# A change to a kernel

A Trainium2 kernel in raw Bass. Each change is traced through the code before it is run; then its result is given, and at the end why.

## The inputs

From the reference program:

~~~python
kernel_name = 'mk_vit_tower_cls_d1_tok_img1024_r4_c0a0ec'
~~~

The reference program's inputs, by name, type and shape:

~~~text
x: float32 [128, 3, 64, 64]
cls_tok: float32 [1, 1, 256]
L0_tok_W: float32 [256, 768]
L0_tok_b: float32 [256]
L0_tok_pos_emb: float32 [16, 256]
L0_attn_wq: float32 [256, 256]
L0_attn_wk_a: float32 [64, 256]
L0_attn_wk_b: float32 [256, 64]
L0_attn_wv_a: float32 [64, 256]
L0_attn_wv_b: float32 [256, 64]
L0_attn_wo: float32 [256, 256]
L0_ffn_Wq: float32 [256, 1024]
L0_ffn_bq: float32 [1024]
L0_ffn_Wk: float32 [256, 1024]
L0_ffn_bk: float32 [1024]
L0_ffn_Wv: float32 [256, 1024]
L0_ffn_bv: float32 [1024]
L0_ffn_Wr: float32 [256, 16]
L0_ffn_br: float32 [16]
L0_ffn_Wo: float32 [256, 256]
L0_ffn_bo: float32 [256]
~~~

## The kernel

This version passes the check below. Parts that the changes do not touch are left out, as marked.

~~~python
from contextlib import ExitStack
import concourse.bass as bass
from concourse import mybir
ALU = mybir.AluOpType
ACT = mybir.ActivationFunctionType
AX_X = mybir.AxisListType.X
F32 = mybir.dt.float32
F16 = mybir.dt.float16
I32 = mybir.dt.int32
P = 128
B = 128
D = 256
KT = D // P
NPATCH = 16
NTOK = NPATCH + 1
PDIM = 768
PKT = PDIM // P
NH1, HD1 = 16, 16
NE, HD2 = 16, 64
NSLOT = 4
EPS = 1e-5
BANK = 512
QROW = 32
IPG = P // QROW
NGRP = B // IPG
CHUNKS = [[0]] + [[4 * c + 1 + i for i in range(4)] for c in range(NPATCH // 4)]
UG = 2
UI = UG * IPG
NU = NGRP // UG
HH = NH1 // 2
ROWH = HH * NTOK
TP = 8
TU = 8
PU = TP * TU
GU = PU // IPG
NV = -(-(B * NSLOT + NE * (TP - 1)) // TP // TU)
NTILE = NV * TU
NPAIR = NTILE * TP
XS, WS = 16.0, 64.0
CONSTS = {}
_at = 0
CST_FIRST = 0
for _name, _n in (("ident", P), ("own_head", HH), ("even", 1), ("odd", 1), ("eps", 1), ("eps_scaled", 1), ("cos", D), ("sin", D),
                  ("before", P), ("one", P), ("tri", NE * NE), ("tile_starts", B // TP), ("pair", NPAIR),
# ... lines 45 to 47 left out
    if _name == "sin":
        CST_FIRST = _at
NCONST = _at
def free(ap, *dims):
    return bass.AP(ap.tensor, ap.offset, [tuple(ap.ap[0])] + [tuple(d) for d in dims])
def flat(ap):
    return ap.rearrange("p a b -> p (a b)")
def build(nc, a, out, pair_rows):
    with ExitStack() as ctx:
        def sb(name, cols, dt=F32):
            return ctx.enter_context(nc.sbuf_tensor(name, [P, cols], dt))
        def sem(name):
            return ctx.enter_context(nc.semaphore(name))
# ... lines 61 to 63 left out
        v1 = r1[:, 4 * UI * ROWH:].rearrange("p (g d) -> p g d", g=NGRP)
# ... lines 65 to 82 left out
        qr = r3[:, 0:2 * B * NTOK].rearrange("p (f n) -> p f n", f=2)
        oT = qr
        kr = r3[:, 4352:8704].rearrange("p (f n) -> p f n", f=2)
        lat = r3[:, 8704:8704 + B * QROW]
# ... lines 87 to 100 left out
        wq_all = sb("wq", KT * 2 * D)[:, :]
        wq = wq_all.rearrange("p (k t d) -> p k t d", k=KT, t=2)
        wo2x = wq_all[:, 0:KT * D].bitcast(F16).rearrange("p (x k d) -> p x k d", x=2, k=KT)
        wlat = sb("wlat", KT * P)[:, :].rearrange("p (k d) -> p k d", k=KT)
        wk = sb("wk", 2 * D)[:, :].rearrange("p (t d) -> p t d", t=2)
        wv = sb("wv", D)
# ... lines 107 to 126 left out
        ps = ctx.enter_context(nc.psum_tensor("ps", [P, 8 * BANK], F32))
        def bank(i, lo=0, hi=BANK):
            return ps[:, i * BANK + lo:i * BANK + hi]
        def const(name):
            lo, hi = CONSTS[name]
            return cst[:, lo:hi]
# ... lines 133 to 139 left out
        embedded = sem("embedded")
# ... lines 141 to 149 left out
        rotated = sem("rotated")
        proj_in = sem("proj_in")
        proj_act = sem("proj_act")
        proj_dve = sem("proj_dve")
        lat_in = sem("lat_in")
        lat_ready = sem("lat_ready")
        v_in = sem("v_in")
        v_act = sem("v_act")
        v_dve = sem("v_dve")
# ... lines 159 to 224 left out
        wo2_split = sem("wo2_split")
        wo2_done = sem("wo2_done")
        y_ready = sem("y_ready")
        stored = sem("stored")
        def turned_pairs(c):
            return sum(-(-len(x) // 2) for x in CHUNKS[:c + 1])
        NPROJ = 4 * len(CHUNKS)
        HALF_PROJ = NPROJ // 2
        def pair_rows_of(v):
            return pair_rows[v * PU:(v + 1) * PU, :].rearrange("(g j) (q d) -> j q g d", j=IPG, q=NTOK)
        def fill_bank(at):
            return at % 4 if at < NFILL else at % 2
        def turn_bank(k, i):
            return i % 2 if k else i
        def turned_heads(k, i, x):
            lo, n = P * BATCHES[i][0], P * len(BATCHES[i])
            return ogT1[:, i % 2, x, 0:n] if k else ogT0[:, x, lo:lo + n]
        BATCHES = [list(range(n, min(n + 4, NTOK))) for n in range(0, NTOK, 4)]
        WO_BANKS = 6
        OG_FIRST = 4
        NFILL = 9
        FILL_ACT = [0, 2, 4, 6, 8]
        FILL_DVE = [1, 3, 5, 7]
        QK_ROUNDS = [range(0, 3), range(3, 6), range(6, TU)]
        TCOL = TP * NTOK
        block = ctx.enter_context(nc.Block())
        @block.sync
        def _(sp):
            def load(name, dst, src):
                sp.dma_start(dst, src).then_inc(ld[name], 16)
            load("cls", h[:, 0, :], a["cls"].partition_broadcast(P))
            load("tokw", tokw, a["tokw"])
            def patches(i):
                load(f"x0_{i}", xT[:, 0, :, P * i:P * i + P], a["x"][0, :, :, P * i:P * i + P])
            patches(0)
            load("tokb", tokb[:, :], a["tokb"].partition_broadcast(P))
            load("pos0", h[:, 1:5, :], a["pos"][0:4].partition_broadcast(P))
            patches(1)
            load("cst", cst[:, 0:CST_FIRST], a["cst"][:, 0:CST_FIRST])
            load("wq", wq, a["wq"])
            patches(2)
            patches(3)
            load("wlat", wlat, a["wlat"])
            load("wk", wk, a["wk"])
            load("x1", xT[:, 1], a["x"][1])
            load("pos1", h[:, 5:, :], a["pos"][4:].partition_broadcast(P))
            load("cst_rest", cst[:, CST_FIRST:], a["cst"][:, CST_FIRST:])
            for c in range(2, 4):
                load(f"x{c}", xT[:, c], a["x"][c])
            load("wv", wv[:, :], a["wv"])
            load("wo1", wo1, a["wo1"])
            load("wo2", wo2, a["wo2"])
            load("wr", wr, a["wr"])
            load("bo", bo[:, :], a["bo"].partition_broadcast(P))
            sp.wait_ge(lat_in, len(CHUNKS))
            sp.wait_ge(proj_in, NPROJ)
            for s in range(4):
                load(f"w{s}", wst[:, s, :], a["w"][s])
            for s in range(2):
                sp.wait_ge(w_low, s + 1)
                load(f"w{4 + s}", wst[:, s, :], a["w"][4 + s])
            for v in range(NV):
                sp.wait_ge(o2_ready, v + 1)
                for j in range(IPG if v < NV - 1 else IPG // 2):
                    sp.dma_start(pair_rows_of(v)[j], o2[QROW * j:QROW * j + NTOK, v % 2])\
                        .then_inc(o2_stored[v % 2], 16)
            STORES = ((0, 4), (4, 8), (8, 12), (12, 15), (15, 17))
            for lo, hi in STORES:
                sp.wait_ge(y_ready, hi)
                sp.dma_start(out[:, lo:hi, :], h[:, lo:hi, :]).then_inc(stored, 16)
            sp.wait_ge(stored, 16 * len(STORES))
        @block.gpsimd
        def _(pool):
            pool.memset(lat, 0.0).then_inc(lat_clear, 1)
            pool.wait_ge(ld["tokb"], 16)
            pool.wait_ge(ld["pos0"], 16)
            def bias(n):
                pool.tensor_tensor(h[:, n, :], h[:, n, :], tokb[:, :], ALU.add).then_inc(hb_ready, 1)
            def rotate(w, i):
                pool.tensor_tensor(w[:, 0, :], w[:, 0, :], const("cos"), ALU.mult).then_inc(turning, 1)
                pool.tensor_tensor(w[:, 1, :], w[:, 1, :], const("sin"), ALU.mult).then_inc(turning, 1)
                pool.wait_ge(turning, 2 * i + 2)
                pool.tensor_tensor(w[:, 0, :], w[:, 0, :], w[:, 1, :], ALU.add).then_inc(rotated, 1)
            for n in CHUNKS[1]:
                bias(n)
            pool.wait_ge(ld["cst"], 16)
            pool.wait_ge(ld["wq"], 16)
            for k in range(KT):
                rotate(wq[:, k], k)
            pool.wait_ge(ld["wk"], 16)
            rotate(wk, KT)
            pool.wait_ge(ld["pos1"], 16)
# ... lines 317 to 319 left out
            def expand(u):
                if u >= 2:
                    pool.wait_ge(s_done, u - 1)
                pool.tensor_tensor(
                    free(kx[:, u % 2, 0, :], (ROWH, UI), (NTOK, HH), (1, NTOK)),
                    free(kr[:, 0, UI * NTOK * u:], (NTOK, UI), (0, HH), (1, NTOK)),
                    free(const("own_head"), (0, UI), (1, HH), (0, NTOK)), ALU.mult).then_inc(kx0_ready, 1)
            def normalise(u):
                pool.wait_ge(rinv_ready, u + 1)
                pool.tensor_tensor(p1[:, u % 2, :, 0:NTOK], p1[:, u % 2, :, 0:NTOK],
                                   free(rinv[:, u % 2, :], (1, 32), (0, NTOK)), ALU.mult).then_inc(norm_done, 1)
            pool.wait_ge(proj_act, HALF_PROJ)
            pool.wait_ge(proj_dve, HALF_PROJ)
            pool.wait_ge(embedded, NPATCH)
            expand(0)
            expand(1)
# ... lines 336 to 339 left out
            def low_half(n):
                pool.wait_ge(xh_ready, n + 1)
                pool.tensor_tensor(xl[:, n, :], xs[:, n % 2, :], xh[:, n, :], ALU.subtract).then_inc(xl_ready, 1)
# ... lines 343 to 345 left out
            for u in range(2):
                pool.memset(free(xg[:, u, 0, NTOK:], (QROW, 2 * KT * PU), (1, 1)), 0.0).then_inc(xg_clear, 1)
                pool.memset(free(xg32[:, u, NTOK // 2 + 1:], (QROW // 2, 2 * KT * PU), (1, QROW // 2 - NTOK // 2 - 1)),
                            0.0).then_inc(xg_clear, 1)
# ... lines 350 to 360 left out
        @block.scalar
        def _(act):
            def turned(c, k):
                i = (turned_pairs(c - 1) if c else 0) + k
                act.wait_ge(xn_turned, i + 1)
                if c >= 2:
                    act.wait_ge(proj_in, 4 * (c - 2) + 2)
                    act.wait_ge(lat_in, c - 1)
                n = min(2, len(CHUNKS[c]) - 2 * k) * P
                nc.scalar.activation(free(xnT[:, c % 2, 0, 2 * P * k:], (512, KT), (1, n)),
                                     free(bank(2 + k), (256, KT), (1, n)), ACT.Copy).then_inc(xnT_ready, 1)
            def project_out(r):
                act.wait_ge(proj_in, r + 1)
                chunk = CHUNKS[r // 4]
                nc.scalar.activation(free((qr if r % 4 < 2 else kr)[:, r % 2, chunk[0]:], (1, len(chunk)), (NTOK, B)),
                                     free(bank(4 + r % 4), (P, len(chunk)), (1, P)), ACT.Copy).then_inc(proj_act, 1)
            act.wait_ge(ld["cst"], 16)
            act.wait_ge(lat_clear, 1)
            def deviation(n):
                act.wait_ge(mv_ready, n + 1)
                nc.scalar.activation(sd[:, n:n + 1], mv[:, n, 1:2], ACT.Sqrt, bias=const("eps")).then_inc(sd_ready, 1)
            def latents_out(c):
                chunk = CHUNKS[c]
                act.wait_ge(lat_in, c + 1)
                for g in range(UG):
                    nc.scalar.activation(
                        free(lat[:, chunk[0] + P * g:], (1, len(chunk)), (QROW * UI, NU), (QROW, IPG)),
                        free(bank(2, g), (P, len(chunk)), (UI, NU), (UG, IPG)), ACT.Copy).then_inc(lat_ready, 1)
            deviation(0)
            for c in range(1, len(CHUNKS) + 1):
                positions = CHUNKS[c] if c < len(CHUNKS) else []
                for n in positions[:3]:
                    deviation(n)
                    if n == positions[0] and c >= 2:
                        project_out(4 * (c - 2) + 2)
                for k in range(-(-len(CHUNKS[c - 1]) // 2)):
                    turned(c - 1, k)
                for n in positions[3:]:
                    deviation(n)
                if not positions:
                    project_out(4 * (c - 2) + 2)
                project_out(4 * (c - 1))
                latents_out(c - 1)
            project_out(4 * (len(CHUNKS) - 1) + 2)
            def v1_out(r):
                act.wait_ge(v_in, r + 1)
                nc.scalar.activation(free(v1[:, 2 * r, :], (1, BANK)), bank(4 + r % 4), ACT.Copy).then_inc(v_act, 1)
            def expand(u):
                if u >= 2:
                    act.wait_ge(s_done, u - 1)
                for e in range(HH):
                    lo = CONSTS["own_head"][0] + e
                    nc.scalar.activation(free(kx[:, u % 2, 1, e * NTOK:], (ROWH, UI), (1, NTOK)),
                                         free(kr[:, 1, UI * NTOK * u:], (NTOK, UI), (1, NTOK)), ACT.Copy,
                                         scale=cst[:, lo:lo + 1]).then_inc(kx1_ready, 1)
            act.wait_ge(proj_act, HALF_PROJ)
            act.wait_ge(proj_dve, HALF_PROJ)
            act.wait_ge(embedded, NPATCH)
            v1_out(0)
            expand(0)
            for r in (2, 4, 6):
                v1_out(r)
            expand(1)
            v1_out(8)
            v1_out(10)
            def odd_heads(u):
                act.wait_ge(pv_done, IPG * (u + 1))
                if u >= 1:
                    act.wait_ge(oT_ready, 2 * u)
                nc.scalar.activation(free(odd_part[:, 0, :], (136, 2), (NTOK, UI), (1, NTOK)),
                                     free(bank(4 + 2 * (u % 2), NTOK), (2 * NTOK, 2), (P, UI), (1, NTOK)),
                                     ACT.Copy, scale=const("odd")).then_inc(odd_ready, 1)
            def split_high(s):
                act.wait_ge(ld[f"w{s}"], 16)
                dst = free(wh[:, s // 2, NE // 2 * (s % 2), :] if s < 4 else wb[:, NE // 2 * (s - 4), :], (1, 1536))
                nc.scalar.activation(dst, wst[:, s % 4, :], ACT.Copy, scale=WS).then_inc(w_high, 1)
            for i in range(NU + 3):
                if i < NU:
# ... lines 439 to 448 left out
                if i % 2 == 0 and 2 <= i < 14:
                    split_high(i // 2 - 1)
            nc.scalar.activation(ident16[:, :], ident, ACT.Copy).then_inc(small, 1)
            for i in range(NTOK + 2):
                if i >= 2:
# ... lines 454 to 464 left out
                if i >= 2:
                    act.wait_ge(xs_ready, n + 1)
                    nc.scalar.activation(xh[:, n, :], xs[:, n % 2, :], ACT.Copy).then_inc(xh_ready, 1)
            nc.scalar.activation(warm[:, :], const("eps"), ACT.Exp).then_inc(small, 1)
            act.wait_ge(nmax_ready, 1)
# ... lines 470 to 472 left out
            def fill_out(v, f):
# ... lines 474 to 481 left out
                else:
                    dst = free(xg[:, v % 2, 0, NPATCH:], (PU * QROW, 4), (QROW, PU))
                    src = free(bank(fill_bank(at)), (PU, 4), (1, PU))
                nc.scalar.activation(dst, src, ACT.Copy).then_inc(fill_act, 1)
            def q_out(v, r):
                act.wait_ge(qk_done, 3 * v + r + 1)
                if v >= 2:
                    act.wait_ge(s2_done, v - 1)
                lo, n = QK_ROUNDS[r][0] * TCOL, TCOL * len(QK_ROUNDS[r])
                nc.scalar.activation(q2[:, v % 2, lo:lo + n], bank(2 + (3 * v + r) % 2, 0, n)[0:HD2], ACT.Copy,
                                     scale=1 / (XS * WS)).then_inc(q2_ready, 1)
            def v_out(v, f):
                act.wait_ge(v2_in, 2 * v + f + 1)
                if v >= 2:
                    act.wait_ge(pv2_done, IPG * (v - 1))
                nc.scalar.activation(free(v2[:, v % 2, 8 * f, :], (1, BANK)), bank(4), ACT.Copy,
                                     scale=1 / (XS * WS)).then_inc(v2_ready, 1)
# ... lines 499 to 501 left out
                def next_fill(f):
                    if v + 1 < NV:
                        fill_out(v + 1, f)
# ... lines 505 to 540 left out
        def _(dve):
            dve.memset(ps[:, 0:4 * BANK], 0.0).then_inc(ps_clear, 1)
            dve.memset(ones[:, :], XS).then_inc(small, 1)
            def norm_stats(n):
                if n:
                    dve.wait_ge(embedded, n)
                    dve.wait_ge(hb_ready, n)
                    dve.tensor_tensor(h[:, n, :], bank((n - 1) % 2, 0, D), h[:, n, :], ALU.add).then_inc(h_ready, 1)
                    dve.wait_ge(h_ready, n)
                dve.bn_stats(stats[:, n, :], h[:, n, :]).then_inc(st_ready, 1)
                dve.wait_ge(st_ready, n + 1)
                dve.bn_aggr(mv[:, n, :], stats[:, n, :]).then_inc(mv_ready, 1)
            def norm_out(n):
                dve.wait_ge(sd_ready, n + 1)
                dve.reciprocal(rstd[:, n:n + 1], sd[:, n:n + 1]).then_inc(rstd_ready, 1)
                dve.wait_ge(rstd_ready, n + 1)
                if n >= 8:
                    c = (n - 8 + 3) // 4
                    dve.wait_ge(xn_turned, turned_pairs(c))
                dve.tensor_scalar(xn[:, n % 8, :], h[:, n, :], mv[:, n, 0:1], rstd[:, n:n + 1],
                                  ALU.subtract, ALU.mult).then_inc(xn_ready, 1)
            def project_out(r):
                dve.wait_ge(proj_in, r + 1)
                chunk = CHUNKS[r // 4]
                dve.tensor_copy(free((qr if r % 4 < 2 else kr)[:, r % 2, chunk[0]:], (1, len(chunk)), (NTOK, B)),
                                free(bank(4 + r % 4), (P, len(chunk)), (1, P))).then_inc(proj_dve, 1)
            dve.wait_ge(ld["cls"], 16)
            norm_stats(0)
            norm_out(0)
            for c in range(1, len(CHUNKS) + 1):
                if c < len(CHUNKS):
                    for n in CHUNKS[c]:
                        norm_stats(n)
                        if n != CHUNKS[c][0]:
                            norm_out(n - 1)
                        elif c >= 2:
                            project_out(4 * (c - 2) + 3)
                    norm_out(CHUNKS[c][-1])
                else:
                    project_out(4 * (c - 2) + 3)
                project_out(4 * (c - 1) + 1)
            project_out(4 * (len(CHUNKS) - 1) + 3)
            def v_out(r):
                dve.wait_ge(v_in, r + 1)
                dve.tensor_copy(free(v1[:, 2 * r, :], (1, BANK)), bank(4 + r % 4)).then_inc(v_dve, 1)
            for r in range(1, 8, 2):
                v_out(r)
            def scores(u):
                return free(bank(2 * (u % 2)), (BANK, 2), (NTOK, 16), (1, NTOK))
            def split_low(s):
                dve.wait_ge(w_high, s + 1)
                if s < 4:
                    dst = free(wl[:, s // 2, NE // 2 * (s % 2), :], (1, 1536))
                    high = free(wh[:, s // 2, NE // 2 * (s % 2), :], (1, 1536))
                    src = wst[:, s % 4, :]
                else:
                    dst = high = free(wb[QROW:2 * QROW, NE // 2 * (s - 4), :], (1, 1536))
                    src = wst[QROW:2 * QROW, s % 4, :]
                dve.scalar_tensor_tensor(out=dst, in0=src, scalar=WS, in1=high, op0=ALU.mult, op1=ALU.subtract)\
                    .then_inc(w_low, 1)
            def soft_in(u):
                dve.wait_ge(s_done, u + 1)
                dve.tensor_reduce(mx[:, u % 2, :], scores(u), AX_X, ALU.max).then_inc(mx_ready, 1)
                dve.wait_ge(mx_ready, u + 1)
                if u >= 2:
                    dve.wait_ge(p1T_ready, u - 1)
                dve.tensor_tensor(free(p1[:, u % 2], (512, 2), (32, 16), (1, NTOK)), scores(u),
                                  free(mx[:, u % 2, :], (16, 2), (1, 16), (0, NTOK)),
                                  ALU.subtract).then_inc(sub_done, 1)
            dve.wait_ge(v_in, NGRP // 4)
            for i in range(NU + 3):
                if 2 <= i < NU + 2:
# ... lines 613 to 631 left out
                if i == 1:
                    v_out(13)
                    v_out(15)
                    dve.wait_ge(v_in, NGRP // 2)
                if i >= 3:
                    u = i - 3
# ... lines 638 to 647 left out
            def residual(n):
                dve.wait_ge(wo1_done, n + 1)
                dve.tensor_tensor(h[:, n, :], bank(n % 4, 0, D), h[:, n, :], ALU.add).then_inc(h2_ready, 1)
            def moments(n):
                dve.wait_ge(h2_ready, n + 1)
                dve.bn_stats(stats[:, NTOK + n, :], h[:, n, :]).then_inc(st2_ready, 1)
            def spread(n):
                dve.wait_ge(st2_ready, n + 1)
                dve.bn_aggr(mv[:, NTOK + n, :], stats[:, NTOK + n, :]).then_inc(mv2_ready, 1)
            def scale(n):
                dve.wait_ge(sd2_ready, n + 1)
                dve.reciprocal(rstd[:, NTOK + n:NTOK + n + 1], sd[:, NTOK + n:NTOK + n + 1]).then_inc(rstd2_ready, 1)
            def shift_of(n):
                dve.wait_ge(rstd2_ready, n + 1)
                dve.scalar_tensor_tensor(out=shift[:, n:n + 1], in0=mv[:, NTOK + n, 0:1], scalar=-1.0,
                                         in1=rstd[:, NTOK + n:NTOK + n + 1], op0=ALU.mult, op1=ALU.mult)\
                    .then_inc(shift_ready, 1)
# ... lines 665 to 676 left out
            def step(ins):
                steps[0] += 1
                ins.then_inc(route, 1)
                dve.wait_ge(route, steps[0])
# ... lines 681 to 698 left out
            step(dve.scalar_tensor_tensor(out=logits, in0=bank(6, 0, NE), scalar=1 / (NTOK * XS),
                                          in1=const("br"), op0=ALU.mult, op1=ALU.add))
            dve.tensor_reduce(nmax, logits, AX_X, ALU.max, negate=True).then_inc(nmax_ready, 1)
            dve.wait_ge(rexp_done, 1)
            step(dve.reciprocal(inv, total))
# ... lines 704 to 735 left out
            dve.tensor_copy(idx[:, :], at_slot).then_inc(idx_ready, 1)
            def one_hot(lo, hi):
                for s in range(NSLOT):
                    if s == 0:
# ... lines 740 to 753 left out
            def fill_out(v, f):
                at = NFILL * v + f
                dve.wait_ge(fill_done, at + 1)
                if v >= 2 and f == 1:
                    dve.wait_ge(v2_in, 2 * (v - 1))
                    dve.wait_ge(qk_done, 3 * (v - 1))
                dve.tensor_copy(free(xg[:, v % 2, f // 2, 8 * (f % 2):], (QROW, PU), (1, 8)),
                                free(bank(fill_bank(at)), (1, PU), (PU, 8))).then_inc(fill_dve, 1)
            def k_out(v, r):
                dve.wait_ge(qk_done, 3 * v + r + 1)
                if v >= 2:
                    dve.wait_ge(s2_done, v - 1)
                lo, n = QK_ROUNDS[r][0] * TCOL, TCOL * len(QK_ROUNDS[r])
                dve.tensor_scalar(k2[:, v % 2, lo:lo + n], bank(2 + (3 * v + r) % 2, 0, n)[HD2:P], 1 / (XS * WS),
                                  None, ALU.mult).then_inc(k2_ready, 1)
            def scores2():
                return free(bank(5), (NTOK, GU), (1, NTOK))
            def soft_in(v):
                dve.wait_ge(s2_done, v + 1)
                dve.tensor_reduce(mx[:, v % 2, 0:GU], scores2(), AX_X, ALU.max).then_inc(mx2_ready, 1)
                dve.wait_ge(mx2_ready, v + 1)
                if v >= 2:
                    dve.wait_ge(p2T_ready, v - 1)
                dve.tensor_tensor(p2[:, v % 2, :, 0:NTOK], scores2(), free(mx[:, v % 2, :], (1, GU), (0, NTOK)),
                                  ALU.subtract).then_inc(sub2_done, 1)
            def soft_out(v):
                dve.wait_ge(exp2_done, v + 1)
                if v >= 2:
                    dve.wait_ge(pv2_done, IPG * (v - 1))
                dve.transpose(free(p2T[:, v % 2], (1, 512)), free(p2[:, v % 2], (1, 512))).then_inc(p2T_ready, 1)
                dve.tensor_reduce(rs[:, v % 2, 0:GU], p2[:, v % 2, :, 0:NTOK], AX_X, ALU.add).then_inc(rs2_ready, 1)
                dve.wait_ge(rs2_ready, v + 1)
                if v >= 2:
                    dve.wait_ge(o2_ready, v - 1)
                dve.reciprocal(rinv[:, v % 2, 0:GU], rs[:, v % 2, 0:GU]).then_inc(rinv2_ready, 1)
            def head_out(v):
                dve.wait_ge(pv2_done, IPG * (v + 1))
                dve.wait_ge(rinv2_ready, v + 1)
                if v >= 2:
                    dve.wait_ge(o2_stored[v % 2], v // 2 * IPG * 16)
                dve.tensor_tensor(o2[:, v % 2], free(bank(6), (HD2, GU), (1, HD2)),
                                  free(rinv[:, v % 2, :], (1, GU), (0, HD2)), ALU.mult).then_inc(o2_ready, 1)
# ... lines 796 to 798 left out
                def next_fill(f):
                    if v + 1 < NV:
                        fill_out(v + 1, f)
# ... lines 802 to 819 left out
            def lay_out(s):
                dve.wait_ge(og_ready[s], 16)
                for lo, hi in ((0, OG_FIRST), (OG_FIRST, NTOK)):
                    dve.tensor_copy(free(og2[:, lo, HD2 * s:], (D, hi - lo), (1, HD2)),
                                    free(og[:, s, HD2 * lo:], (HD2, hi - lo), (1, HD2))).then_inc(og2_dve, 1)
            def low_heads(k, i):
                e = len(BATCHES) * k + i
                dve.wait_ge(ogT_high, e + 1)
                dve.scalar_tensor_tensor(out=turned_heads(k, i, 1), in0=bank(turn_bank(k, i), 0, P * len(BATCHES[i])),
                                         scalar=XS, in1=turned_heads(k, i, 0), op0=ALU.mult, op1=ALU.subtract)\
                    .then_inc(ogT_ready, 1)
# ... lines 831 to 846 left out
        def _(pe):
            def embed(n):
                c, i = divmod(n - 1, 4)
                pe.wait_ge(ld[f"x{c}" if c else f"x0_{i}"], 16)
                if n > 2:
                    pe.wait_ge(h_ready, n - 2)
                for k in range(PKT):
                    mm = pe.matmul(bank((n - 1) % 2, 0, D), xT[:, c, k, i * P:(i + 1) * P], tokw[:, k, :],
                                   start=k == 0, stop=k == PKT - 1)
                mm.then_inc(embedded, 1)
            def turn(c, k):
                pe.wait_ge(xn_ready, CHUNKS[c][min(2 * k + 1, len(CHUNKS[c]) - 1)] + 1)
                if c >= 1 and k == 0:
                    pe.wait_ge(lat_ready, UG * c)
                if c >= 2 and k == 1:
                    pe.wait_ge(xnT_ready, turned_pairs(c - 1))
                for i, n in enumerate(CHUNKS[c][2 * k:2 * k + 2]):
                    for t in range(KT):
                        mm = pe.transpose(bank(2 + k, 256 * t + P * i, 256 * t + P * i + P),
                                          xn[:, n % 8, P * t:P * t + P], ident)
                mm.then_inc(xn_turned, 1)
            def project(r, moving, weights, kts):
                if r >= 4:
                    pe.wait_ge(proj_dve if r % 2 else proj_act, (r - 4) // 2 + 1)
                n = P * len(CHUNKS[r // 4])
                for k in range(kts):
                    mm = pe.matmul(bank(4 + r % 4, 0, n), weights(k)[:, P * (r % 2):P * (r % 2) + P], moving(k),
                                   start=k == 0, stop=k == kts - 1)
                mm.then_inc(proj_in, 1)
            def q_and_latents(c):
                n = P * len(CHUNKS[c])
                pe.wait_ge(xnT_ready, turned_pairs(c))
                if c == 0:
                    pe.wait_ge(rotated, 2)
                tokens = lambda k: xnT[:, c % 2, k, 0:n]
                project(4 * c, tokens, lambda k: wq[:, k, 0, :], KT)
                project(4 * c + 1, tokens, lambda k: wq[:, k, 0, :], KT)
                if c == 0:
                    pe.wait_ge(ld["wlat"], 16)
                for k in range(KT):
                    mm = pe.matmul(bank(2, 0, n), wlat[:, k, :], tokens(k), start=k == 0, stop=k == KT - 1)
                mm.then_inc(lat_in, 1)
            def keys(c):
                if c == 0:
                    pe.wait_ge(rotated, 3)
                pe.wait_ge(lat_ready, UG * (c + 1))
                latents = lambda k: free(lat[:, CHUNKS[c][0]:], (1, len(CHUNKS[c])), (QROW, B))
                project(4 * c + 2, latents, lambda k: wk[:, 0, :], 1)
                project(4 * c + 3, latents, lambda k: wk[:, 0, :], 1)
            pe.wait_ge(ps_clear, 1)
            pe.wait_ge(ld["tokw"], 16)
            for c in range(1, len(CHUNKS) + 1):
                positions = CHUNKS[c] if c < len(CHUNKS) else []
                for n in positions[:3]:
                    embed(n)
                    if n == positions[0] and c >= 2:
                        keys(c - 2)
                if c == 1:
                    pe.wait_ge(ld["cst"], 16)
                for k in range(-(-len(CHUNKS[c - 1]) // 2)):
                    turn(c - 1, k)
                for n in positions[3:]:
                    embed(n)
                if not positions:
                    keys(c - 2)
                q_and_latents(c - 1)
            keys(len(CHUNKS) - 1)
            def scores(u):
                pe.wait_ge(kx0_ready, u + 1)
                pe.wait_ge(kx1_ready, HH * (u + 1))
                if u >= 2:
                    pe.wait_ge(sub_done, u - 1)
                for f in range(2):
                    for i in range(UI):
                        j, at = QROW * (i % IPG), i // IPG * ROWH
                        img = UI * u + UG * (i % IPG) + i // IPG
                        mm = pe.matmul(bank(2 * (u % 2) + f, at, at + ROWH)[j:j + NTOK],
                                       qr[:, f, NTOK * img:NTOK * img + NTOK],
                                       kx[:, u % 2, f, ROWH * i:ROWH * i + ROWH], start=True, stop=True)
                mm.then_inc(s_done, 1)
            def weigh(u):
# ... lines 928 to 930 left out
                for turn, j in enumerate((0, 2, 1, 3)):
                    rows = slice(QROW * j, QROW * j + NTOK)
                    if turn >= 2:
                        pe.wait_ge(pv_done, IPG * u + turn - 1)
                    for g in range(UG):
                        for f in range(2):
                            at = 2 * P * (j % 2) + P * g + 2 * NTOK * f
                            for c in range(4):
                                b = 16 * f + HH * g + 2 * c
                                lo = P * f + QROW * c
                                mm = pe.matmul(bank(4 + 2 * (u % 2) + j // 2, at, at + 2 * NTOK)[QROW * c:QROW * c + QROW],
                                               v1[rows, UG * u + g, lo:lo + QROW],
                                               p1T[rows, u % 2, b:b + 2, 0:NTOK], start=True, stop=True)
                    mm.then_inc(pv_done, 1)
            pe.wait_ge(ld["wv"], 16)
            for r in range(NGRP // 2):
                if r == 8:
                    scores(0)
                if r == 12:
                    scores(1)
                if r < 4:
                    pe.wait_ge(proj_dve if r % 2 else proj_act, HALF_PROJ - 1 + r // 2)
                else:
                    pe.wait_ge(v_dve if r % 2 else v_act, (r - 4) // 2 + 1)
                for i in range(2):
                    g = 2 * r + i
                    mm = pe.matmul(bank(4 + r % 4, D * i, D * i + D), lat[:, P * g:P * g + P], wv[:, :],
                                   start=True, stop=True)
                mm.then_inc(v_in, 1)
            pe.wait_ge(v_act, NGRP // 4)
            pe.wait_ge(v_dve, NGRP // 4)
            for u in range(NU):
                if u + 2 < NU:
                    scores(u + 2)
                weigh(u)
# ... lines 966 to 968 left out
            def sum_tokens(n):
                pe.wait_ge(xl_ready, n + 1)
                for k in range(KT):
                    for x in (xh, xl):
                        mm = pe.matmul(bank(4 + k, 0, P), x[:, n, P * k:P * k + P], ident16[:, :],
                                       start=n == 0 and x is xh, stop=n == NTOK - 1 and x is xl)
                return mm
            SUM_LAG = 5
            for n in range(NTOK + SUM_LAG):
# ... lines 978 to 993 left out
            chosen = rt[:, 64:80]
            pe.matmul(bank(6, 32, 32 + NE), const("before"), chosen, start=True, stop=True).then_inc(ranks_done, 1)
            pe.matmul(bank(7, 0, NE), const("one"), chosen, start=True, stop=True).then_inc(ranks_done, 1)
            pe.wait_ge(head_col, 1)
            pe.matmul(bank(7, 64, 64 + NTILE)[0:1], rt[:, 193:194], ident[:, 0:NTILE], start=True, stop=True)\
# ... lines 999 to 1017 left out
            def gathered(v):
                pe.wait_ge(fill_act, len(FILL_ACT) * (v + 1))
                pe.wait_ge(fill_dve, len(FILL_DVE) * (v + 1))
            TERMS = [(k, w, x) for k in range(KT) for w, x in ((wh, 0), (wl, 0), (wh, 1))]
# ... lines 1022 to 1054 left out
            def scores2(v):
                pe.wait_ge(q2_ready, 3 * (v + 1))
                pe.wait_ge(k2_ready, 3 * (v + 1))
                if v >= 1:
                    pe.wait_ge(sub2_done, v)
                for p in range(PU):
                    j, at = QROW * (p % IPG), p // IPG * NTOK
                    mm = pe.matmul(bank(5, at, at + NTOK)[j:j + NTOK], q2[:, v % 2, NTOK * p:NTOK * p + NTOK],
                                   k2[:, v % 2, NTOK * p:NTOK * p + NTOK], start=True, stop=True)
                mm.then_inc(s2_done, 1)
            def weigh2(v, j):
                pe.wait_ge(p2T_ready, v + 1)
                pe.wait_ge(v2_ready, 2 * (v + 1))
                if v >= 1:
                    pe.wait_ge(o2_ready, v)
                rows = slice(QROW * j, QROW * j + NTOK)
                for g in range(GU):
                    mm = pe.matmul(bank(6 + g // 8, g % 8 * HD2, g % 8 * HD2 + HD2)[rows],
                                   p2T[rows, v % 2, g, 0:NTOK], v2[rows, v % 2, g, :], start=True, stop=True)
                mm.then_inc(pv2_done, 1)
# ... lines 1075 to 1078 left out
            def heads_of(v):
                _, head = nc.values_load_multi_w_load_instructions(
                    heads[0:1, TU * v:TU * v + TU], engines=(mybir.EngineType.PE,), min_val=0, max_val=NE - 1,
                    skip_runtime_bounds_check_because="a count of heads, and no more than NE - 1")
                return head
# ... lines 1084 to 1087 left out
                def next_fill(f):
                    if v + 1 < NV:
                        gather(v + 1, f)
                def last_weigh(j):
                    if v >= 1:
                        weigh2(v - 1, j)
                def fill(f):
                    return lambda: next_fill(f)
# ... lines 1096 to 1107 left out
            def turn_heads(k, i):
                e = len(BATCHES) * k + i
                pe.wait_ge(og2_dve, 2 * (k + 1) - (i == 0))
                pe.wait_ge(og2_act, 2 * (k + 1) - (i == 0))
                if k == 1:
                    pe.wait_ge(ogT_ready, i + 1 if i < 2 else e - 1)
                for at, n in enumerate(BATCHES[i]):
                    mm = pe.transpose(bank(turn_bank(k, i), P * at, P * at + P), og2[:, n, P * k:P * k + P], ident)
                mm.then_inc(og_turned, 1)
# ... lines 1117 to 1133 left out
    part = np.arange(P)
    tab = np.zeros((P, NCONST), np.float32)
    def put(name, value):
        lo, hi = CONSTS[name]
        tab[:, lo:hi] = value
# ... lines 1139 to 1158 left out
def kernel(**inputs):
# ... lines 1160 to 1164 left out
    def tiled(w):
        return np.ascontiguousarray(w.reshape(-1, P, w.shape[1]).transpose(1, 0, 2))
    rows = np.concatenate([np.arange(D), np.arange(D) ^ 1])
    image = i["x"].reshape(B, 3, 4, 16, 4, 16).transpose(2, 1, 3, 5, 4, 0).reshape(4, PKT, P, 512)
    wk = np.zeros((P, 2 * D), np.float32)
    wk[:64] = i["L0_attn_wk_b"][rows].T
    wv = np.zeros((P, D), np.float32)
# ... lines 1172 to 1185 left out
        "wq": tiled(i["L0_attn_wq"][rows].T).reshape(P, KT, 2, D),
# ... lines 1187 to 1196 left out
    aps = {n: nc.dram_tensor(f"in_{n}", v.shape, mb.dt.from_np(v.dtype), kind="ExternalInput").ap()
           for n, v in arrays.items()}
    out = nc.dram_tensor("out", (B, NTOK, D), F32, kind="ExternalOutput").ap()
    pair_rows = nc.dram_tensor("pair_rows", (NPAIR, NTOK * HD2), F32, kind="Internal").ap()
# ... lines 1201 to 1204 left out
~~~

## The check

Each version is built for the chip and then run in the instruction-level simulator with its race detector on. The run must end, and the outputs must be finite and agree with the reference within bounds. A version can fail by a data race, a semaphore race, a deadlock, NaN or inf, wrong values, a read of memory that it has not written, or a refusal by the build. The simulator fills memory that was never written with NaN and refuses most reads of bytes that still belong to an earlier tile. The race detector takes semaphore waits and drains, with what follows from them, as order. Queue order serves between TensorE's matmuls and transposes, except in the row-tile case below; on another engine it does not order a compute instruction's write after an earlier compute instruction's read, whatever the distance. It also counts as data races, when nothing orders them, two engines on one PSUM bank and 32-partition quadrant, reads included; two matmuls from different row tiles of one tiling mode into one bank and quadrant; and two Pool instructions in which different Q7 cores both read or both write the same 16 partitions, the cores being counted from each operand's start partition. A wait on an engine's compute instruction covers its earlier compute instructions. Most reads of SBUF or PSUM bytes last written under another tensor's name are refused, padding included.

## Change 1, to the kernel above

~~~diff
--- before.py
+++ after.py
@@ -228,8 +228,16 @@
         stored = sem("stored")
         def turned_pairs(c):
             return sum(-(-len(x) // 2) for x in CHUNKS[:c + 1])
-        NPROJ = 4 * len(CHUNKS)
+        NQ = 2 * len(CHUNKS)
+        NPROJ = 2 * NQ
         HALF_PROJ = NPROJ // 2
+        ALONE = 3
+        def proj_chunk(r):
+            return CHUNKS[r % NQ // 2]
+        def proj_bank(r):
+            return 4 + r % 4 if r < NQ else 4 + r % 2
+        def v_bank(r):
+            return 6 + r % 2 if r < 12 else 4 + r % 4
         def pair_rows_of(v):
             return pair_rows[v * PU:(v + 1) * PU, :].rearrange("(g j) (q d) -> j q g d", j=IPG, q=NTOK)
         def fill_bank(at):
@@ -247,6 +255,7 @@
         FILL_DVE = [1, 3, 5, 7]
         QK_ROUNDS = [range(0, 3), range(3, 6), range(6, TU)]
         TCOL = TP * NTOK
+        V_AFTER = {r: r - NQ - ALONE if r >= NQ + ALONE else -1 for r in range(NQ, NPROJ)}
         block = ctx.enter_context(nc.Block())
         @block.sync
         def _(sp):
@@ -364,16 +373,16 @@
                 i = (turned_pairs(c - 1) if c else 0) + k
                 act.wait_ge(xn_turned, i + 1)
                 if c >= 2:
-                    act.wait_ge(proj_in, 4 * (c - 2) + 2)
+                    act.wait_ge(proj_in, 2 * (c - 1))
                     act.wait_ge(lat_in, c - 1)
                 n = min(2, len(CHUNKS[c]) - 2 * k) * P
                 nc.scalar.activation(free(xnT[:, c % 2, 0, 2 * P * k:], (512, KT), (1, n)),
                                      free(bank(2 + k), (256, KT), (1, n)), ACT.Copy).then_inc(xnT_ready, 1)
             def project_out(r):
                 act.wait_ge(proj_in, r + 1)
-                chunk = CHUNKS[r // 4]
-                nc.scalar.activation(free((qr if r % 4 < 2 else kr)[:, r % 2, chunk[0]:], (1, len(chunk)), (NTOK, B)),
-                                     free(bank(4 + r % 4), (P, len(chunk)), (1, P)), ACT.Copy).then_inc(proj_act, 1)
+                chunk = proj_chunk(r)
+                nc.scalar.activation(free((qr if r < NQ else kr)[:, r % 2, chunk[0]:], (1, len(chunk)), (NTOK, B)),
+                                     free(bank(proj_bank(r)), (P, len(chunk)), (1, P)), ACT.Copy).then_inc(proj_act, 1)
             act.wait_ge(ld["cst"], 16)
             act.wait_ge(lat_clear, 1)
             def deviation(n):
@@ -391,20 +400,15 @@
                 positions = CHUNKS[c] if c < len(CHUNKS) else []
                 for n in positions[:3]:
                     deviation(n)
-                    if n == positions[0] and c >= 2:
-                        project_out(4 * (c - 2) + 2)
                 for k in range(-(-len(CHUNKS[c - 1]) // 2)):
                     turned(c - 1, k)
                 for n in positions[3:]:
                     deviation(n)
-                if not positions:
-                    project_out(4 * (c - 2) + 2)
-                project_out(4 * (c - 1))
+                project_out(2 * (c - 1))
                 latents_out(c - 1)
-            project_out(4 * (len(CHUNKS) - 1) + 2)
             def v1_out(r):
                 act.wait_ge(v_in, r + 1)
-                nc.scalar.activation(free(v1[:, 2 * r, :], (1, BANK)), bank(4 + r % 4), ACT.Copy).then_inc(v_act, 1)
+                nc.scalar.activation(free(v1[:, 2 * r, :], (1, BANK)), bank(v_bank(r)), ACT.Copy).then_inc(v_act, 1)
             def expand(u):
                 if u >= 2:
                     act.wait_ge(s_done, u - 1)
@@ -413,15 +417,17 @@
                     nc.scalar.activation(free(kx[:, u % 2, 1, e * NTOK:], (ROWH, UI), (1, NTOK)),
                                          free(kr[:, 1, UI * NTOK * u:], (NTOK, UI), (1, NTOK)), ACT.Copy,
                                          scale=cst[:, lo:lo + 1]).then_inc(kx1_ready, 1)
+            act.wait_ge(embedded, NPATCH)
+            for r in range(NQ, NPROJ, 2):
+                project_out(r)
+                if V_AFTER[r + 1] >= 0 and V_AFTER[r + 1] % 2 == 1:
+                    v1_out(V_AFTER[r + 1] - 1)
             act.wait_ge(proj_act, HALF_PROJ)
             act.wait_ge(proj_dve, HALF_PROJ)
-            act.wait_ge(embedded, NPATCH)
-            v1_out(0)
             expand(0)
-            for r in (2, 4, 6):
+            for r in range(V_AFTER[NPROJ - 1] + 1, 10, 2):
                 v1_out(r)
             expand(1)
-            v1_out(8)
             v1_out(10)
             def odd_heads(u):
                 act.wait_ge(pv_done, IPG * (u + 1))
@@ -561,9 +567,9 @@
                                   ALU.subtract, ALU.mult).then_inc(xn_ready, 1)
             def project_out(r):
                 dve.wait_ge(proj_in, r + 1)
-                chunk = CHUNKS[r // 4]
-                dve.tensor_copy(free((qr if r % 4 < 2 else kr)[:, r % 2, chunk[0]:], (1, len(chunk)), (NTOK, B)),
-                                free(bank(4 + r % 4), (P, len(chunk)), (1, P))).then_inc(proj_dve, 1)
+                chunk = proj_chunk(r)
+                dve.tensor_copy(free((qr if r < NQ else kr)[:, r % 2, chunk[0]:], (1, len(chunk)), (NTOK, B)),
+                                free(bank(proj_bank(r)), (P, len(chunk)), (1, P))).then_inc(proj_dve, 1)
             dve.wait_ge(ld["cls"], 16)
             norm_stats(0)
             norm_out(0)
@@ -573,17 +579,17 @@
                         norm_stats(n)
                         if n != CHUNKS[c][0]:
                             norm_out(n - 1)
-                        elif c >= 2:
-                            project_out(4 * (c - 2) + 3)
                     norm_out(CHUNKS[c][-1])
-                else:
-                    project_out(4 * (c - 2) + 3)
-                project_out(4 * (c - 1) + 1)
-            project_out(4 * (len(CHUNKS) - 1) + 3)
+                project_out(2 * (c - 1) + 1)
             def v_out(r):
                 dve.wait_ge(v_in, r + 1)
-                dve.tensor_copy(free(v1[:, 2 * r, :], (1, BANK)), bank(4 + r % 4)).then_inc(v_dve, 1)
-            for r in range(1, 8, 2):
+                dve.tensor_copy(free(v1[:, 2 * r, :], (1, BANK)), bank(v_bank(r))).then_inc(v_dve, 1)
+            dve.wait_ge(embedded, NPATCH)
+            for r in range(NQ + 1, NPROJ, 2):
+                project_out(r)
+                if V_AFTER[r] >= 0 and V_AFTER[r] % 2 == 1:
+                    v_out(V_AFTER[r])
+            for r in range(V_AFTER[NPROJ - 1] + 2, 8, 2):
                 v_out(r)
             def scores(u):
                 return free(bank(2 * (u % 2)), (BANK, 2), (NTOK, 16), (1, NTOK))
@@ -865,13 +871,13 @@
                         mm = pe.transpose(bank(2 + k, 256 * t + P * i, 256 * t + P * i + P),
                                           xn[:, n % 8, P * t:P * t + P], ident)
                 mm.then_inc(xn_turned, 1)
-            def project(r, moving, weights, kts):
+            def project(r, moving):
                 if r >= 4:
                     pe.wait_ge(proj_dve if r % 2 else proj_act, (r - 4) // 2 + 1)
-                n = P * len(CHUNKS[r // 4])
-                for k in range(kts):
-                    mm = pe.matmul(bank(4 + r % 4, 0, n), weights(k)[:, P * (r % 2):P * (r % 2) + P], moving(k),
-                                   start=k == 0, stop=k == kts - 1)
+                n = P * len(proj_chunk(r))
+                for k in range(KT):
+                    mm = pe.matmul(bank(proj_bank(r), 0, n), wq[:, k, 0, P * (r % 2):P * (r % 2) + P], moving(k),
+                                   start=k == 0, stop=k == KT - 1)
                 mm.then_inc(proj_in, 1)
             def q_and_latents(c):
                 n = P * len(CHUNKS[c])
@@ -879,38 +885,26 @@
                 if c == 0:
                     pe.wait_ge(rotated, 2)
                 tokens = lambda k: xnT[:, c % 2, k, 0:n]
-                project(4 * c, tokens, lambda k: wq[:, k, 0, :], KT)
-                project(4 * c + 1, tokens, lambda k: wq[:, k, 0, :], KT)
+                project(2 * c, tokens)
+                project(2 * c + 1, tokens)
                 if c == 0:
                     pe.wait_ge(ld["wlat"], 16)
                 for k in range(KT):
                     mm = pe.matmul(bank(2, 0, n), wlat[:, k, :], tokens(k), start=k == 0, stop=k == KT - 1)
                 mm.then_inc(lat_in, 1)
-            def keys(c):
-                if c == 0:
-                    pe.wait_ge(rotated, 3)
-                pe.wait_ge(lat_ready, UG * (c + 1))
-                latents = lambda k: free(lat[:, CHUNKS[c][0]:], (1, len(CHUNKS[c])), (QROW, B))
-                project(4 * c + 2, latents, lambda k: wk[:, 0, :], 1)
-                project(4 * c + 3, latents, lambda k: wk[:, 0, :], 1)
             pe.wait_ge(ps_clear, 1)
             pe.wait_ge(ld["tokw"], 16)
             for c in range(1, len(CHUNKS) + 1):
                 positions = CHUNKS[c] if c < len(CHUNKS) else []
                 for n in positions[:3]:
                     embed(n)
-                    if n == positions[0] and c >= 2:
-                        keys(c - 2)
                 if c == 1:
                     pe.wait_ge(ld["cst"], 16)
                 for k in range(-(-len(CHUNKS[c - 1]) // 2)):
                     turn(c - 1, k)
                 for n in positions[3:]:
                     embed(n)
-                if not positions:
-                    keys(c - 2)
                 q_and_latents(c - 1)
-            keys(len(CHUNKS) - 1)
             def scores(u):
                 pe.wait_ge(kx0_ready, u + 1)
                 pe.wait_ge(kx1_ready, HH * (u + 1))
@@ -942,21 +936,57 @@
                                                v1[rows, UG * u + g, lo:lo + QROW],
                                                p1T[rows, u % 2, b:b + 2, 0:NTOK], start=True, stop=True)
                     mm.then_inc(pv_done, 1)
+            def key_wait(r):
+                c = r % NQ // 2
+                pe.wait_ge(lat_ready, UG * (c + 1))
+                before = r - 2 if c else NQ - 2 + r % 2
+                pe.wait_ge(proj_dve if r % 2 else proj_act, before // 2 + 1)
+            def key_half(r, i):
+                chunk = proj_chunk(r)
+                part = chunk[2 * i:2 * i + 2]
+                if not part:
+                    return
+                lo, n = 2 * P * i, P * len(part)
+                mm = pe.matmul(bank(proj_bank(r), lo, lo + n), wk[0:64, 0, P * (r % 2):P * (r % 2) + P],
+                               free(lat[0:64, part[0]:], (1, len(part)), (QROW, B)), start=True, stop=True)
+                if part[-1] == chunk[-1]:
+                    mm.then_inc(proj_in, 1)
+            def value_wait(r):
+                if r == 0:
+                    pe.wait_ge(lat_ready, UG * len(CHUNKS))
+                if r < 2:
+                    pe.wait_ge(proj_dve if r % 2 else proj_act, 3 + 1)
+                elif r in (12, 13):
+                    pe.wait_ge(proj_dve if r % 2 else proj_act, HALF_PROJ)
+                else:
+                    before = r - 2 if r < 12 else r - 4
+                    pe.wait_ge(v_dve if r % 2 else v_act, before // 2 + 1)
+            def value_half(r, i):
+                g = 2 * r + i
+                mm = pe.matmul(bank(v_bank(r), D * i, D * i + D), lat[64:P, P * g:P * g + P], wv[64:P, :],
+                               start=True, stop=True)
+                if i:
+                    mm.then_inc(v_in, 1)
+            pe.wait_ge(rotated, 3)
+            for r in range(NQ, NQ + ALONE):
+                key_wait(r)
+                key_half(r, 0)
+                key_half(r, 1)
             pe.wait_ge(ld["wv"], 16)
-            for r in range(NGRP // 2):
-                if r == 8:
+            for r in range(NQ + ALONE, NPROJ):
+                key_wait(r)
+                value_wait(V_AFTER[r])
+                for i in range(2):
+                    key_half(r, i)
+                    value_half(V_AFTER[r], i)
+            for r in range(V_AFTER[NPROJ - 1] + 1, NGRP // 2):
+                if r == 10:
                     scores(0)
-                if r == 12:
+                if r == 13:
                     scores(1)
-                if r < 4:
-                    pe.wait_ge(proj_dve if r % 2 else proj_act, HALF_PROJ - 1 + r // 2)
-                else:
-                    pe.wait_ge(v_dve if r % 2 else v_act, (r - 4) // 2 + 1)
-                for i in range(2):
-                    g = 2 * r + i
-                    mm = pe.matmul(bank(4 + r % 4, D * i, D * i + D), lat[:, P * g:P * g + P], wv[:, :],
-                                   start=True, stop=True)
-                mm.then_inc(v_in, 1)
+                value_wait(r)
+                value_half(r, 0)
+                value_half(r, 1)
             pe.wait_ge(v_act, NGRP // 4)
             pe.wait_ge(v_dve, NGRP // 4)
             for u in range(NU):
~~~

### Trace

1. The diff, hunk by hunk.
 - Constants: CHUNKS has 5 entries, so NQ = 10, NPROJ = 20, HALF_PROJ = 10 and ALONE = 3. New are `proj_chunk`, `proj_bank` (q rounds 0..9 on banks 4..7, key rounds 10..19 on banks 4 and 5) and `v_bank` (rounds 0..11 on banks 6 and 7, rounds 12..15 on banks 4..7).
 - `V_AFTER` maps key rounds to value rounds.
 - ScalarE: the xnT reuse wait becomes `2 * (c - 1)`; project_out is renumbered; key evacuations move behind the q phase; v1_out calls are rearranged.
 - VectorE: the same for odd rounds, with v_out.
 - TensorE: `project` serves q only; `keys` is removed; `key_half` reads wk and lat partitions 0..63; `value_half` reads lat and wv partitions 64..127; scores(0) and scores(1) move to r == 10 and r == 13.
 - Semaphores touched: proj_in, proj_act, proj_dve, lat_ready, v_in, v_act, v_dve, embedded and rotated.

2. q phase, c = 1 (chunk 0): project(0) and project(1) write banks 4 and 5 with no reuse wait. ps_clear covers only the memset of banks 0..3. For c = 3 (chunk 2): project(4) waits `(4 - 4) // 2 + 1` = 1 on proj_act, which is ScalarE's round 0, the last user of bank 4. The last pair, rounds 8 and 9, waits for 3 on each count, which covers rounds 4 and 5 on banks 4 and 5. The reuse is ordered.

3. xnT reuse: does `act.wait_ge(proj_in, 2 * (c - 1))` cover the readers of xnT[c % 2]? For c = 2 the readers are rounds 0 and 1, so the count is 2, and the latents are covered by `lat_in, c - 1` = 1. For c = 4 the count is 6, covering rounds 4 and 5. This closes.

4. Waits lost with `keys(c - 2)`: it held `lat_ready, UG * (c - 1)`. `turn(c, 0)` still waits `lat_ready, UG * c` before it rewrites bank 2, and `turn(c, 1)` still waits xnT_ready for bank 3. `rotated, 3` now stands before the first key. Nothing from the removed function is missing here.

5. First keys. r = 10: key_wait has c = 0, lat_ready >= 2, before = 8, proj_act >= 5. That is q round 8, the last user of bank 4. r = 11: before = 9, proj_dve >= 5, bank 5. r = 12: c = 1, before = 10, proj_act >= 6, and bank 4 was last written by key round 10. In chunk 0 the second half has an empty `part` and returns, after half 0 has incremented proj_in. Each round therefore gives one increment.

6. Could row tiles collide? Keys use rows 0..63 and values rows 64..127. The Trainium skill's PSUM page says that different row tiles may not write one bank at the same time. In the mixed loop keys write banks 4 and 5 while values write 6 and 7, so the banks are disjoint. Value round 0 on bank 6 waits proj_act >= 4 (q round 6), and round 1 on bank 7 waits proj_dve >= 4 (q round 7). Both prior contents are evacuated first. Operand halves of each matmul share their start partition (0 with 0, 64 with 64).

7. Does the key half lose rows of wk? The printed host line `wk[:64] = ...` fills only the first 64 rows of a zero array, so contracting 0..63 gives the same sum. The filling of wv is left out of the print, so its zero half is not established here.

8. V_AFTER by hand: 10, 11, 12 give -1; 13→0, 14→1, 15→2, 16→3, 17→4, 18→5, 19→6. TensorE's mixed loop thus issues value rounds 0..6.

9. Who evacuates those rounds? ScalarE's loop takes r = 10, 12, 14, 16, 18 and tests `V_AFTER[r + 1] >= 0 and V_AFTER[r + 1] % 2 == 1`. The arguments are 11, 13, 15, 17, 19 with values -1, 0, 2, 4, 6. None is odd, so no v1_out is issued in the loop.

10. VectorE's loop takes r = 11, 13, 15, 17, 19 and tests the same parity on `V_AFTER[r]`: -1, 0, 2, 4, 6. No v_out is issued there. The tail `range(V_AFTER[NPROJ - 1] + 2, 8, 2)` is range(8, 8, 2), which is empty, so rounds 1, 3, 5 and 7 are never taken by these loops.

11. ScalarE's tail is `range(V_AFTER[NPROJ - 1] + 1, 10, 2)` = 7, 9, which are odd rounds. These come after `act.wait_ge(proj_act, HALF_PROJ)` and the same wait on proj_dve, both for 10.

12. Does TensorE depend on those missing increments inside the mixed loop?
 - r = 13: value_wait(0) wants lat_ready >= 10 and proj_act >= 4. Both can be met.
 - r = 14: key_wait wants proj_act >= 7 (round 12); value_wait(1) wants proj_dve >= 4. Both can be met. proj_in reaches 15.
 - r = 15: key_wait has before = 13, so proj_dve >= 7, which rounds 1, 3, 5, 7, 9, 11, 13 supply. Then value_wait(2) takes the else branch: before = 0, `pe.wait_ge(v_act, 1)`.

13. Can v_act reach 1? Its increment is in v1_out. ScalarE runs project_out(10), (12) and (14), the last needing proj_in >= 15, which holds. Next is project_out(16), waiting proj_in >= 17. TensorE stands at r = 15 before key_half(15), so proj_in stays at 15. The first v1_out in ScalarE's order is v1_out(7), behind project_out(18) and the HALF_PROJ waits. ScalarE waits for TensorE and TensorE for ScalarE.

14. Could another engine break the ring? VectorE has done project_out(13) and waits proj_in >= 16 for round 15. The left-out evacuation lines in the attention loops come after this point in their queues, so they cannot supply the count. GpSimd waits `proj_act, HALF_PROJ` and SyncE waits `proj_in, NPROJ` = 20. Neither writes v_act in the printed lines. The ring is closed on every schedule.

15. Anything met sooner? The kr writes follow `embedded, NPATCH` and each round's proj_in, and no v1_out or v_out writes v1 before the stall. The operands are plain SBUF slices at partitions 0 and 64 and fp32 PSUM outputs. No earlier race or refusal shows.

16. Weighing: the parity tests and tail ranges do not fit an odd ALONE of 3, so value rounds 0, 2, 4, 6 and 8 have no evacuation by ScalarE. The forecast is a hang, with TensorE stopped at `v_act >= 1` before value round 2 and ScalarE at `proj_in >= 17`. It is certain and comes ahead of any wrong value from the misassigned v1_out(7) and v1_out(9).

Verdict before the run: it deadlocks (chance of passing: 2 in 100).

### Result

The version deadlocked.

~~~text
DeadlockException: Deadlock detected!
simulate(): machine quiescent with 26 timeline(s) still parked — deadlock:
  Core 0: PE waits for ACT, ACT waits for PE.
  Core 0: PE is stuck at I-2500 (Matmult, kernel.py:950): v_act (Sem148) is 0 and must be >= 1. ACT I-433 (Activation, kernel.py:411) would add 1, but comes 11 instructions after I-419, where ACT is stuck; 4 more instructions would add to it.
  Core 0: ACT is stuck at 
~~~

## Trying a fix

Steps 9 to 13 found it: the Matmult at kernel.py:950 waits `v_act` >= 1 in value round 2, while ACT, cut off in the message, sits at `project_out(16)`. The parity tests and tails need an even `ALONE`; 4 mends all four places and keeps three keys alone.

~~~diff
--- before.py
+++ after.py
@@ -232,5 +232,5 @@
         NPROJ = 2 * NQ
         HALF_PROJ = NPROJ // 2
-        ALONE = 3
+        ALONE = 4
         def proj_chunk(r):
             return CHUNKS[r % NQ // 2]
~~~

Key rounds 14 to 19 now carry value rounds 0 to 5. ScalarE evacuates 0, 2, 4, then 6, 8, 10; VectorE 1, 3, 5, then 7. Each printed `v_act` and `v_dve` wait is met by an earlier evacuation, and keys and values keep separate banks until both `HALF_PROJ` waits. The risk left is in unprinted lines: the order of `v_out(9)` and `v_out(11)` around `soft_in`, and the rows of `wv`. Chance of passing: 88 in 100.

The patched version passed the check.

The pass confirms that an `ALONE` of 4 cures the fault; no other even value and no chip was run. It gives up one mixed round: "keeps three keys alone" is false, since key rounds 10 to 13 now run alone. Line 950 is `key_half`'s matmul, so the stuck Matmult is key round 15's, held by the wait of `value_wait(2)`. "Each printed `v_act` and `v_dve` wait" overreaches: value round 11's rests on a left-out `v_out(9)` and value round 15's on a left-out `v_out(11)`. The forecast named those lines as its risk. The two later waits for `NGRP // 4` rest on left-out evacuations as well.

## Why change 1 failed

The deciding rule comes from the code: a wait is met only by increments already made or that can still be issued while it stands. Before the change both evacuating engines listed their value rounds outright, as in `range(1, 8, 2)`, and no offset chose them. The Trainium skill's page on debugging hangs lists unsatisfiable semaphore waits as a cause, so a chip would hang too (not run).

The trace in hindsight. Steps 9, 12 and 13 decided it; 12 and 13 hold. In step 9 "None is odd" is false of -1, which is odd in Python too (`-1 % 2 == 1`) and is kept out by the `>= 0` test; the conclusion that no `v1_out` is issued in the loop stands. Step 14's placing of the later evacuations leans on left-out lines; the message puts the nearest `v_act` increment beyond ACT's stuck point, which settles that for ScalarE. Step 7 left the zero rows of `wv` open; the patched version still contracts only rows 64 to 127, and its outputs agree. The misassigned `v1_out(7)` and `v1_out(9)` of step 16 are gone from the patched version, whose ScalarE tail takes rounds 6 and 8; their effect on values was not run. The patched version also keeps the row-tile split of keys and values, and the checker raised no objection, in line with step 6.

To carry over. When a change interleaves two round sequences with an offset, list for each consumer loop the rounds it really takes, parity filter included, and match them with the producer's rounds and its bank-reuse waits before judging the order.
